# A change to a kernel

A Trainium2 kernel in raw Bass. Each change is traced through the code before it is run; then its result is given, and at the end why.

## The inputs

The reference program's inputs, by name, type and shape:

~~~text
L0_attn_x: float32 [8, 256, 128]
L0_attn_wq_sem: float32 [128, 64]
L0_attn_wk_sem: float32 [128, 64]
L0_attn_wq_geo: float32 [128, 64]
L0_attn_wk_geo: float32 [128, 64]
L0_attn_wv: float32 [128, 128]
L0_attn_wo: float32 [128, 128]
L0_attn_k_sem_null: float32 [64]
L0_attn_k_geo_null: float32 [64]
L0_attn_v_null: float32 [128]
L0_ffn_attn_norm_w: float32 [128]
L0_ffn_ffn_norm_w: float32 [128]
L0_ffn_qkv_w: float32 [128, 1536]
L0_ffn_qkv_b: float32 [1536]
L0_ffn_proj_w: float32 [1024, 128]
L0_ffn_proj_b: float32 [128]
L0_ffn_attn_sink: float32 [16]
L0_ffn_gate_w: float32 [128, 32]
L0_ffn_gate_b: float32 [32]
L0_ffn_W_up: float32 [32, 128, 256]
L0_ffn_W_down: float32 [32, 128, 128]
~~~

## The kernel

This version passes the check below. Parts that the changes do not touch are left out, as marked.

~~~python
import math
from contextlib import ExitStack
import numpy as np
import concourse.bass as bass
from concourse import mybir
ACT = mybir.ActivationFunctionType
ALU = mybir.AluOpType
AX = mybir.AxisListType
F32 = mybir.dt.float32
F32R = mybir.dt.float32r
BF16 = mybir.dt.bfloat16
U32 = mybir.dt.uint32
I32 = mybir.dt.int32
BATCH, T, D = 8, 256, 128
P = 128
TILES = BATCH * T // P
# ... lines 17 to 22 left out
HD = 4
VD = 8
E, TOPK, DFF = 32, 4, 128
# ... lines 26 to 28 left out
ROUNDS = BATCH // 2
UNITS = 2 * 2 * 4
# ... lines 31 to 34 left out
assert TOKENS * TOPK // P + E - 1 <= NBLOCKS
# ... lines 36 to 63 left out
T_ONE = T_IOTA16 + TILES
# ... lines 65 to 70 left out
def shape_constants():
# ... lines 72 to 80 left out
    ffn = rotary(angle, DH ** -0.5, sign) + rotary(angle, 1.0, sign)
# ... lines 82 to 86 left out
    mid = rotary(angle, HD ** -0.5, sign) + rotary(angle, 1.0, sign)
# ... lines 88 to 92 left out
    sixteen = np.tile(np.arange(TILES, dtype=f32) * P, (P, 1))
    table = np.concatenate(ffn + mid + [np.eye(P, dtype=f32), head, iota, blocks, part, region, sixteen,
# ... lines 95 to 98 left out
    before = (query < key).astype(f32)
# ... lines 100 to 106 left out
    def at(self, name, value):
        return self.sems[name], value + self.past[name]
ATTENTION_SIGNALS = dict(
# ... lines 110 to 115 left out
    base_ready=(1, 0), x1_ready=(2, 2), square_ready=(2, 0), rms_step=(4, 0), h2_ready=(2, 0), h2T_ready=(2, 0),
    gate_step=(10, 0), pick_step=(8, 0), pick_ready=(2, 0), picked=(2, 0), place_step=(8, 0),
    top_shift=(2, 0), top_exp=(2, 0), sent0=(32, 0), sent1=(32, 0), sent2=(32, 0), sent3=(32, 0), placed=(2, 0),
    gathered0=(0, 64), gathered1=(0, 64), combined=(0, 8), settled=(0, 1), )
PRIMED = ("exp_done", "pT_ready", "pT1_ready", "yraw_ready", "scores_full", "x1_ready", "place_step", "picked", "placed")
# ... lines 121 to 124 left out
HOLD_US = dict(turn_x=(0.6, 1.0), rope=(1.6, 1.5), value=(0.6, 2.5), null=(0.4, 0.8), weigh=(1.0, 1.0), result=(0.3, 16.5),
               turn_p0=(0.65, 1.5), turn_p1=(0.65, 4.0), turn_r=(0.4, 2.5), project=(2.0, 1.0), turn_h=(0.4, 2.0),
               gate=(0.3, 0.8), place=(0.3, 0.8))
# ... lines 128 to 135 left out
class Frame:
    def __init__(self, now, steps, weigh):
        self.now, self.steps, self.weigh = now, steps, weigh
    def unit(self, lag):
        for k, s in self.now:
            if lag <= s < UNITS + lag:
                return k, s - lag
        return None
class Layer:
    def __init__(self, ffn, signals):
        self.ffn, self.signals = ffn, signals
        self.ropes = QB + KB if ffn else 2
        self.width = DH if ffn else VD
        self.values = KV * DH if ffn else P
        self.lag = lag = 1 if ffn else 2
        self.blocks = ["k0", "q0", "q1", "k1"] + [f"q{n}" for n in range(2, QB)] if ffn else ["k0", "q0"]
        rope = [("rope", i) for i in range(self.ropes)]
        value = [("value", 0), ("value", 1)]
        self.front = [("turn_x", 0)] + (rope[:8] + value[:1] + rope[8:] + value[1:] if ffn else
                                        rope + value + [("null", 0), ("null", 1)])
        at = [4, 5, 5, 6, 6, 6, 7, 8, 9, 9, 10, 10, 10] if ffn else [4, 5, 5, 6, 6, 7, 7]
# ... lines 157 to 163 stand in the diff
                steps[4 * lt + 13].append((0, "gate", lt))
                steps[4 * lt + 16].append((0, "place", lt))
        for ahead in (1, 2):
            for step, slot in zip(self.front, at):
                steps[8 * (ahead - 1) + slot].append((ahead,) + step)
        self.plan = []
        self.now, self.until, self.last = 0.0, [0.0] * SIDE, [None] * SIDE
        self.side = [self.bank_for(kind, self.freed_by(0, 0, kind, arg)) for kind, arg in self.front]
        self.turned, self.result = {}, {}
        n = len(self.front)
        for f in range(UNITS * (ROUNDS - 1) + self.slots):
            now = [(k, f - UNITS * k) for k in range(ROUNDS) if 0 <= f - UNITS * k < self.slots]
            todo = [(k, step) for k, s in now for step in steps[s] if not step[0] or 2 * k + step[0] < BATCH]
            frame = Frame(now, [], None)
            todo.sort(key=lambda what: (what[1][0] == 0, what[1][1] == "place"))
            todo = todo[0:1] + sorted(todo[1:], key=lambda what: (what[1][1] == "place", what[1][0] != 0))
            self.now = max(self.now + SCORES_US, FRAME_US * f)
            for k, step in todo[0:1]:
                n = self.step(frame, k, step, n)
            if frame.unit(lag + 1):
                k, s = frame.unit(lag + 1)
                if ffn:
                    frame.weigh = n
                    self.side.append(self.bank_for("weigh", ("yraw_ready", UNITS * k + s + 1)))
# ... lines 188 to 190 left out
            if frame.unit(lag):
                k, s = frame.unit(lag)
                self.turned[k, s] = [self.bank_for("turn_p0", ("pT_ready", UNITS * k + s + 1))]
                if s // 4 % 2:
                    self.turned[k, s].append(
                        self.bank_for("turn_p1", ("pT1_ready", UNITS // 2 * k + 4 * (s // 8) + s % 4 + 1)))
            for k, step in todo[1:]:
                n = self.step(frame, k, step, n)
            self.plan.append(frame)
        assert n == BATCH * ATTENTION_SIGNALS["misc_full"][0 if ffn else 1]
    def step(self, frame, k, step, n):
        ahead, kind, arg = step
        frame.steps.append((k, step, n))
        self.side.append(self.bank_for(kind, self.freed_by(k, 2 * k + ahead, kind, arg)))
# ... lines 205 to 212 left out
    def freed_by(self, k, b, kind, arg):
# ... lines 214 to 221 left out
        if kind == "turn_r":
# ... lines 223 to 229 left out
        return "place_step", 4 * (4 * k + arg) + 1
def build(nc, x, table, masks, ffn_w, mid_w, columns, rows, w_up, w_down, out):
# ... lines 232 to 237 left out
    with ExitStack() as ctx:
# ... lines 239 to 245 left out
        xr = sb("xr", [P, TILES * D])
# ... lines 247 to 303 left out
        idxf = sb("idxf", [P, TOPK])
        experts_of = sb("experts_of", [P, TILES, TOPK])
        place_of = sb("place_of", [P, TILES, TOPK])
        ntop = sb("ntop", [P, 1])
        etop = sb("etop", [P, TOPK])
        esum = sb("esum", [P, 1])
        wtop = sb("wtop", [P, TILES, TOPK])
        picks = sb("picks", [P, TOPK, E])
# ... lines 312 to 314 left out
        picked = sb("picked", [P, E], BF16)
        earlier = sb("earlier", [P, E], BF16)
        rank = sb("rank", [P, E])
        ranks = sb("ranks", [P, TOPK, E])
        place = sb("place", [P, TOPK])
        row_at = sb("row_at", [P, 4, TOPK], U32)
        first_at = sb("first_at", [P, E])
        matched = sb("matched", [P, 4 * TOPK, E])
        moved = sb("moved", [P, 4 * TOPK])
        answer_at = sb("answer_at", [P, TILES, TOPK], U32)
        answer = sb("answer", [P, 2, 2, TOPK, D])
        nb_more = sb("nb_more", [E, TILES])
# ... lines 327 to 337 left out
        last_answers = shared[:, 0:TILES * TOPK * D].rearrange("p (t k d) -> p t k d", t=TILES, k=TOPK)
# ... lines 339 to 346 left out
        loaded_third = sem("loaded_third")
        cleared = sem("cleared")
        permuted = sem("permuted")
        pads_zero = sem("pads_zero")
        tail_gathered = [sem(f"tail_gathered{n}") for n in range(TILES)]
        tail_step = sem("tail_step")
        blanked = [sem(f"blanked{n}") for n in range(4)]
        prep = sem("prep")
        phase_done = sem("phase_done")
        stored = sem("stored")
        mid_sems = {s: sem(f"mid_{s}") for s, n in ATTENTION_SIGNALS.items() if n[1]}
        ffn_sems = {s: sem(f"ffn_{s}") for s, n in ATTENTION_SIGNALS.items() if n[0]}
        expert_sems = {s: sem(f"expert_{s}") for s in EXPERT_SIGNALS}
        layers = [Layer(True, Signals(ffn_sems, {s: primed(s) for s in ffn_sems})),
                  Layer(False, Signals(mid_sems, {s: primed(s) for s in mid_sems})),
                  Layer(True, Signals(ffn_sems, {s: primed(s) + int(BATCH * ATTENTION_SIGNALS[s][0])
                                                 for s in ffn_sems}))]
# ... lines 364 to 382 stand in the diff
        def take(L, steps, front_step, tail_step):
            for k, (ahead, kind, arg), use in steps:
                misc = side_of(L, use)
                if ahead:
                    front_step(2 * k + ahead, ahead % 2, misc, use, kind, arg)
                else:
                    tail_step(k, misc, use, kind, arg)
        def first_front(L, front_step):
            for n, (kind, arg) in enumerate(L.front):
                front_step(0, 0, side_of(L, n), n, kind, arg)
        def at_slot(frame, slots):
            for k, s in frame.now:
                for n, slot in enumerate(slots):
                    if s == slot:
                        yield k, n
        def ahead_at(frame, slot):
            for k, s in frame.now:
# ... lines 400 to 402 left out
        def fetches_at(frame):
            for k, s in frame.now:
                if k < ROUNDS - 1:
# ... lines 406 to 427 left out
        def _(sp):
# ... lines 429 to 452 left out
            load(stream[:, 4:TILES, :], tokens[:, 4:TILES, :], loaded_third)
# ... lines 454 to 458 left out
            def attention(L):
                if L.ffn:
                    if L is layers[0]:
                        sp.dma_start(routed[E * REGION:XROWS, :].rearrange("(p r) d -> p (r d)", p=P),
                                     nothing[:, 0:D]).then_inc(pads_zero, 16)
                S = L.signals
                def spread_rows(k, lt):
                    tile, par = 4 * k + lt, lt % 2
                    turn = 2 * k + lt // 2
                    sp.wait_ge(*S.at("rT_ready", tile + 1))
                    if later(k) or lt > 1:
                        sp.wait_ge(*S.at(f"r_loaded{par}", (32 if L.ffn else 16) * turn))
                    if L.ffn:
                        sp.dma_start(turned[par], rT[:, par, 0:P]).then_inc(S[f"rT_stored{par}"], 16)
                    else:
                        sp.dma_start(turned_both[par], rT[:, par, :].unsqueeze(1).broadcast_to([H, VD, 2 * P]))\
                            .then_inc(S[f"rT_stored{par}"], 16)
                    sp.wait_ge(*S.at(f"rT_stored{par}", 16 * (turn + 1)))
                    if later(k) or lt > 1:
                        sp.wait_ge(*S.at("yT_ready", tile - 1))
                    if L.ffn:
                        for side in range(2):
                            rows_of = turned[par].rearrange("(g s n) q -> s g (n q)", s=2, n=2)[side]
                            sp.dma_start(spread[DH * side:DH * side + DH, par, :].rearrange("p (g c) -> p g c", g=G),
                                         rows_of.unsqueeze(0).broadcast_to([DH, G, 2 * P]))\
                                .then_inc(S[f"r_loaded{par}"], 16)
                    else:
                        sp.dma_start(spread[:, par, 0:2 * P], turned_both[par].rearrange("h d q -> (h d) q"))\
                            .then_inc(S[f"r_loaded{par}"], 16)
                def load_experts(e, down):
                    W = moe[layers.index(L) // 2]
                    two = slice(e, e + 2)
                    if down:
                        sp.dma_start(by_expert[:, two, 2 * DFF:EW], w_down[two].rearrange("e f d -> f e d"))\
                            .then_inc(W["w_loaded"], 16)
                    else:
                        sp.dma_start(by_expert[:, two, 0:2 * DFF], w_up[two].rearrange("e d f -> d e f"))\
# ... lines 496 to 502 stand in the diff
                body()
            def experts(number):
                S = moe[number]
                L = layers[2 * number]
                for n in range(4):
                    sp.wait_ge(*L.signals.at(f"sent{n}", BATCH * 32))
                sp.wait_ge(pads_zero, 16)
                sp.wait_ge(*S.at("plan_step", 7))
                def store(g):
                    sp.wait_ge(*S.at("y_ready", g + 1))
                    sp.dma_start(answers[P * GROUP * g:P * GROUP * (g + 1), :].rearrange("(b p) d -> p b d", p=P),
                                 ey[:, g % YSLOTS, :, :]).then_inc(S[f"y_stored{g % YSLOTS}"], 16)
                for g in range(NGROUPS):
                    blocks = range(BY_POOL, GROUP)
                    rows = [sp.value_load(block_rows[0:1, GROUP * g + b:GROUP * g + b + 1], min_val=0,
                                          max_val=XROWS - P) for b in blocks]
                    if g >= XSLOTS:
                        sp.wait_ge(*S.at("x_full", g - XSLOTS + 1))
                    for b, at in zip(blocks, rows):
                        sp.dma_start(rows_in[:, g % XSLOTS, b, :], routed[bass.ds(at, P), :])\
                            .then_inc(S[f"x_loaded{g % XSLOTS}"], 16)
                    if g >= XSLOTS:
                        store(g - XSLOTS)
                for g in range(NGROUPS - XSLOTS, NGROUPS):
                    store(g)
            sp.wait_ge(cleared, 1)
            program(sp, attention, experts)
# ... lines 530 to 535 left out
        def _(pe):
            pe.wait_ge(loaded_first, 16 * LOADS[0])
            pe.wait_ge(prep, 16)
            def attention(L):
                S = L.signals
# ... lines 541 to 543 left out
                def front_step(b, par, misc, use, kind, i):
# ... lines 545 to 558 left out
                    elif kind == "value":
                        if not later(b) and L is layers[0]:
# ... lines 561 to 568 left out
                def tail_step(k, misc, use, kind, arg):
# ... lines 570 to 572 left out
                    if kind == "turn_r":
# ... lines 574 to 584 left out
                    elif kind == "turn_h":
                        pe.wait_ge(*S.at("h2_ready", tile + 1))
# ... lines 587 to 590 left out
                    elif kind == "place":
                        pe.wait_ge(*S.at("pick_ready", tile + 1))
                        pe.matmul(misc[:, 0:E], mk[:, B_BEFORE:B_BEFORE + P], picked[:, :], start=True, stop=False)
                        last = pe.matmul(misc[:, 0:E], mk[:, B_ONE:B_ONE + P], earlier[:, :], start=False, stop=True)
                    last.then_inc(S["misc_full"], 1)
                def ffn_scores(k, s, half):
# ... lines 597 to 599 left out
                    if half == 0:
                        if later(k) or s > 1:
                            pe.wait_ge(*S.at("exp_done", UNITS * k + s - 1))
# ... lines 603 to 617 left out
                def mid_scores(k, s, half):
                    b, j, lt, g = 2 * k + s // 8, s // 8, s // 4, s % 4
                    if half == 0:
                        if later(k) or s > 1:
                            pe.wait_ge(*S.at("exp_done", UNITS * k + s - 1))
# ... lines 623 to 646 left out
                def turn_probs(k, s):
                    lt = s // 4
                    pe.wait_ge(*S.at("exp_done", UNITS * k + s + 1))
# ... lines 650 to 656 left out
                def weigh(k, s, use):
                    b, j, lt, g = 2 * k + s // 8, s // 8, s // 4, s % 4
                    pe.wait_ge(*S.at("pT_ready", UNITS * k + s + 1))
# ... lines 660 to 685 left out
                def body():
                    for frame in L.plan:
                        if frame.unit(0):
                            k, s = frame.unit(0)
                            scores(k, s, 0)
                        take(L, frame.steps[0:1], front_step, tail_step)
                        if frame.unit(0):
                            scores(k, s, 1)
                        if frame.unit(L.lag + 1):
                            k, s = frame.unit(L.lag + 1)
                            use = frame.weigh
                            weigh(k, s, use)
                        if frame.unit(L.lag):
                            k, s = frame.unit(L.lag)
                            turn_probs(k, s)
                        take(L, frame.steps[1:], front_step, tail_step)
                body()
# ... lines 703 to 708 stand in the diff
                pe.matmul(ps[0:E, BANK_HT, 0:NBLOCKS], mk[0:E, B_UPTO:B_UPTO + E], nb[:, 0:NBLOCKS],
                          start=True, stop=True)
                pe.matmul(ps[:, BANK_XT, 256:256 + E], nb[:, :], mk[0:E, B_BEFORE:B_BEFORE + E],
                          start=True, stop=True).then_inc(S["end_full"], 1)
                pe.wait_ge(*S.at("end_step", 2))
                pe.matmul(ps[:, BANK_Y, 0:2 * NBLOCKS], ones, chosen[:, :, :].rearrange("e a b -> e (a b)"),
                          start=True, stop=True).then_inc(S["plan_full"], 1)
                pe.wait_ge(*S.at("plan_step", 7))
                pe.wait_ge(*S.at("w_loaded", 16 * E))
                def offset(g, b):
                    c = GROUP * g + b
                    return pe.value_load(block_w[0:1, c:c + 1], min_val=0, max_val=(E - 1) * EW)
                def turn_rows(g):
                    pe.wait_ge(*S.at(f"x_loaded{g % XSLOTS}", 16 * (GROUP - BY_POOL) * (g // XSLOTS + 1)))
                    pe.wait_ge(*S.at(f"x_pooled{g % XSLOTS}", 16 * BY_POOL * (g // XSLOTS + 1)))
                    if g >= 1:
                        pe.wait_ge(*S.at("xT_ready", g))
# ... lines 726 to 728 left out
                def ups(g, at, ahead):
# ... lines 730 to 732 left out
                    for b in range(GROUP):
# ... lines 734 to 736 left out
                        if ahead is not None and b in (1, 3):
                            ahead.append(offset(g + 1, b // 2))
# ... lines 739 to 758 left out
                for g in range(NGROUPS + 1):
# ... lines 760 to 765 left out
                    if more:
                        at[g + 2].append(offset(g + 2, 2))
                    if g < NGROUPS:
                        turn_h(g)
                    if more:
                        at[g + 2].append(offset(g + 2, 3))
                    if g >= 1:
                        downs(g - 1, at[g - 1])
            program(pe, attention, experts)
        @block.vector
        def _(dve):
# ... lines 777 to 781 left out
            dve.memset(earlier[:, :], 0.0).then_inc(prep, 1)
# ... lines 783 to 800 left out
            def attention(L):
                S = L.signals
# ... lines 803 to 806 left out
                def moments(b):
# ... lines 808 to 810 left out
                    dve.tensor_scalar(powers[:, 0, :], mv[:, :, 1], EPS, None, ALU.add).then_inc(S["pow_ready"], 1)
                    if L.ffn:
                        dve.tensor_scalar(powers[:, 1, :], mv[:, :, 1], 1.0 + EPS, EPS * EPS, ALU.mult, ALU.add)\
# ... lines 814 to 829 left out
                def front_step(b, par, misc, use, kind, i):
                    if kind == "rope":
# ... lines 832 to 844 left out
                        for n, to in enumerate((rot_a, rot_b)):
                            src, angle = misc[:, n * T:(n + 1) * T], tb[:, t0 + n * T:t0 + (n + 1) * T]
                            if L.ffn:
# ... lines 848 to 850 left out
                                last = dve.scalar_tensor_tensor(to[:, i % 2, :], src, bias, angle, ALU.add, ALU.mult)
# ... lines 852 to 854 left out
                        if L.ffn and is_key:
# ... lines 856 to 858 left out
                            dve.tensor_tensor(keyT[:, par, kb, :], rot_a[:, i % 2, :], rot_b[:, i % 2, :], ALU.add)\
                                .then_inc(S["k_ready"], 1)
                    elif kind == "value":
# ... lines 862 to 864 left out
                        if L.ffn:
                            dve.tensor_tensor(v[:, par, i, :], misc[:, 0:KV * DH], row[:, R_BV:R_BV + KV * DH],
                                              ALU.add).then_inc(S["v_ready"], 1)
# ... lines 868 to 881 left out
                def row_max(k, s):
                    lt, g = s // 4, s % 4
                    dve.wait_ge(*S.at("scores_full", UNITS * k + s + 1))
                    dve.tensor_reduce(top1[:, s % 2, :], score_view(L, s, lt), AX.X, ALU.max, negate=True)\
                        .then_inc(S["rowmax"], 1)
                    dve.wait_ge(*S.at("rowmax", UNITS * k + s + 1))
                    dve.tensor_tensor(shift[:, lt % 2, 4 * g:4 * g + 4], top1[:, s % 2, :],
                                      negated(lt)[:, 4 * g:4 * g + 4], ALU.min).then_inc(S["shift_ready"], 1)
                def copy_pT(k, s):
                    dve.wait_ge(*S.at("pT_full", UNITS * k + s + 1))
                    dve.tensor_copy(pT[:, s % 2, 0, :], ps[:, BANK_SIDE + L.turned[k, s][0][0], :]).then_inc(S["pT_ready"], 1)
                def sink_shift(k, lt):
                    dve.wait_ge(*S.at("shift_ready", UNITS * k + 4 * lt + 4))
                    dve.tensor_tensor(sshift[:, lt % 2, :], shift[:, lt % 2, :], negated(lt), ALU.subtract)\
                        .then_inc(S["sink_shift"], 1)
                def normaliser(k, lt):
                    tile = 4 * k + lt
                    dve.wait_ge(*S.at("exp_done", UNITS * k + 4 * lt + 4))
                    dve.wait_ge(*S.at("sink_exp", tile + 1))
                    dve.tensor_tensor(by_head(denom[:, lt % 2, :]), by_head(total[:, lt % 2, :]),
                                      rows_by_head(L, sexp[:, lt % 2, :]), ALU.add)\
# ... lines 903 to 907 left out
                def tail_step(k, misc, use, kind, arg):
                    if kind not in ("project", "gate", "place"):
# ... lines 910 to 914 left out
                    if kind == "project" and L.ffn:
                        dve.tensor_tensor(x1[:, :], misc[:, 0:D], base[:, lt // 2, lt % 2, :], ALU.add)\
                            .then_inc(S["x1_ready"], 1)
                        dve.wait_ge(*S.at("x1_ready", tile + 1))
                        dve.scalar_tensor_tensor(xt, x1[:, :], 0.5, xt, ALU.mult, ALU.add)
                    elif kind == "project":
                        dve.tensor_tensor(xt, misc[:, 0:D], xt, ALU.add).then_inc(S["x1_ready"], 1)
                    elif kind == "gate":
                        G0 = 5 * tile
                        dve.wait_ge(*S.at("place_step", 4 * tile))
                        dve.tensor_tensor(gl[:, :], misc[:, 0:E], row[:, R_GB:R_GB + E], ALU.add)\
# ... lines 926 to 933 left out
                        dve.tensor_copy(idxf[:, :], idx[:, 0:TOPK]).then_inc(S["gate_step"], 1)
                        dve.wait_ge(*S.at("gate_step", G0 + 4))
                        shape = [P, TOPK, E]
# ... lines 937 to 939 left out
                    elif kind == "place":
                        G0 = 4 * tile
                        shape = [P, TOPK, E]
                        dve.wait_ge(*S.at("pick_step", 4 * tile + 4))
                        dve.tensor_tensor(rank[:, :], misc[:, 0:E], tb[:, T_BASE:T_BASE + E], ALU.add)\
                            .then_inc(S["place_step"], 1)
                        dve.wait_ge(*S.at("place_step", G0 + 1))
                        dve.tensor_tensor(ranks[:, :, :], picks[:, :, :], rank[:, :].unsqueeze(1).broadcast_to(shape),
                                          ALU.mult).then_inc(S["place_step"], 1)
                        dve.wait_ge(*S.at("place_step", G0 + 2))
                        dve.wait_ge(*S.at("placed", tile))
                        dve.tensor_reduce(place[:, :], ranks[:, :, :], AX.X, ALU.add).then_inc(S["place_step"], 1)
                        dve.wait_ge(*S.at("place_step", G0 + 3))
                        if later(k):
                            dve.wait_ge(*S.at(f"sent{lt}", 64 * k))
                        dve.tensor_copy(row_at[:, lt, :], place[:, :]).then_inc(S["place_step"], 1)
                def combine(b, par):
                    dve.wait_ge(*S.at(f"gathered{par}", 64 * (b - par) + 128))
                    for n in range(TOPK):
                        for t in range(2):
# ... lines 960 to 963 left out
                            dve.scalar_tensor_tensor(xt, answer[:, par, t, n, :], w, xt, ALU.mult, ALU.add)\
# ... lines 965 to 974 left out
                first_front(L, front_step)
                if L is layers[0]:
                    dve.wait_ge(loaded_third, 16 * LOADS[2])
                    dve.wait_ge(loaded_second, 16 * LOADS[1])
                def body():
                    for frame in L.plan:
                        take(L, frame.steps[0:1], front_step, tail_step)
                        if frame.unit(0):
                            k, s = frame.unit(0)
                            row_max(k, s)
                        for kk, lt in at_slot(frame, (4, 8, 12, 16)):
                            sink_shift(kk, lt)
                        for b, par in ahead_at(frame, 1 if L.ffn else 2):
                            moments(b)
                        if frame.unit(L.lag):
                            k, s = frame.unit(L.lag)
                            copy_pT(k, s)
# ... lines 992 to 998 stand in the diff
                                combine(b, par)
                            statistics(b)
                            dve.wait_ge(*S.at("stats", 2 * b + 2))
                body()
            def experts(number):
                S = moe[number]
                count = ps[0:E, BANK_XT, 0:NBLOCKS]
                end = ps[0:E, BANK_HT, 0:NBLOCKS]
                plan = ps[:, BANK_Y, 0:2 * NBLOCKS].rearrange("p (a b) -> p a b", a=2)
                block = tb[:, T_CID:T_CID + NBLOCKS]
                dve.wait_ge(*S.at("count_full", 1))
                dve.memset(earlier[:, :], 0.0)
                dve.tensor_tensor(nb_more[:, :], count[:, 0:TILES], tb[0:E, T_IOTA16:T_IOTA16 + TILES], ALU.is_gt)\
                    .then_inc(S["nb_step"], 1)
                dve.wait_ge(*S.at("nb_step", 1))
                dve.tensor_reduce(nb_one[:, :], nb_more[:, :], AX.X, ALU.add).then_inc(S["nb_step"], 1)
                dve.wait_ge(*S.at("nb_step", 2))
# ... lines 1016 to 1026 left out
                dve.scalar_tensor_tensor(block_row[:, :], block, 0.0, plan[:, 1, :], ALU.add, ALU.subtract)\
# ... lines 1028 to 1034 left out
                dve.scalar_tensor_tensor(region_row[:, :], plan[:, 0, :], float(REGION), block_row[:, :],
                                         ALU.mult, ALU.add).then_inc(S["plan_step"], 1)
# ... lines 1037 to 1039 left out
                dve.tensor_scalar(rows_at[:, :], region_row[:, :], float(E * REGION), tb[:, T_PART:T_PART + 1],
                                  ALU.min, ALU.add).then_inc(S["plan_step"], 1)
# ... lines 1042 to 1055 left out
                def find_answers(q, step):
                    tiles = slice(4 * q, 4 * q + 4)
                    shape = [P, 4 * TOPK, E]
                    if step == 0:
                        if q:
                            dve.wait_ge(*S.at("at_step", 3 * q))
                        mine = experts_of[:, tiles, :].rearrange("p t k -> p (t k)")
                        dve.tensor_tensor(matched[:, :, :], iota.unsqueeze(1).broadcast_to(shape),
                                          mine.unsqueeze(2).broadcast_to(shape), ALU.is_equal)\
                            .then_inc(S["at_step"], 1)
                    elif step == 1:
                        dve.wait_ge(*S.at("at_step", 3 * q + 1))
                        dve.tensor_tensor(matched[:, :, :], matched[:, :, :],
                                          first_at[:, :].unsqueeze(1).broadcast_to(shape), ALU.mult)\
                            .then_inc(S["at_step"], 1)
                    elif step == 2:
                        dve.wait_ge(*S.at("at_step", 3 * q + 2))
                        if q:
                            dve.wait_ge(*S.at("at_ready", q))
                        dve.tensor_reduce(moved[:, :], matched[:, :, :], AX.X, ALU.add).then_inc(S["at_step"], 1)
                    else:
                        dve.wait_ge(*S.at("at_step", 3 * q + 3))
                        dve.tensor_tensor(answer_at[:, tiles, :].rearrange("p t k -> p (t k)"),
                                          place_of[:, tiles, :].rearrange("p t k -> p (t k)"), moved[:, :], ALU.add)\
                            .then_inc(S["at_ready"], 1)
                for g in range(NGROUPS):
                    gated(g)
                    if 4 <= g < 20:
                        find_answers((g - 4) // 4, (g - 4) % 4)
                    copy_h(g)
                if number:
                    for b in range(BATCH):
                        for t in range(2):
                            dve.wait_ge(tail_gathered[2 * b + t], 16 * TOPK)
                        for n in range(TOPK):
                            for t in range(2):
                                tile = 2 * b + t
                                if n:
                                    dve.wait_ge(tail_step, 8 * b + 2 * n + t - 1)
                                xt = xr[:, tile * P:(tile + 1) * P]
                                last = dve.scalar_tensor_tensor(xt, last_answers[:, tile, n, :], wtop[:, tile, n:n + 1],
                                                                xt, ALU.mult, ALU.add)
                                last.then_inc(tail_step, 1)
            program(dve, attention, experts)
        @block.scalar
        def _(act):
# ... lines 1102 to 1111 left out
            def attention(L):
                S = L.signals
# ... lines 1114 to 1121 left out
                def exps(k, s):
                    lt, g = s // 4, s % 4
                    act.wait_ge(*S.at("shift_ready", UNITS * k + s + 1))
# ... lines 1125 to 1133 left out
                def copy_pT1(k, s):
                    act.wait_ge(*S.at("pT_full", UNITS * k + s + 1))
# ... lines 1136 to 1150 left out
                def tail_step(k, misc, use, kind, arg):
                    lt = arg
                    tile = 4 * k + lt
                    if kind == "turn_r":
# ... lines 1155 to 1167 left out
                    elif kind == "gate":
                        act.wait_ge(*S.at("top_shift", tile + 1))
                        act.activation(etop[:, :], top8[:, 0:TOPK], ACT.Exp, bias=ntop[:, :], accum_out=esum[:, :])\
                            .then_inc(S["top_exp"], 1)
                first_front(L, front_step)
                def blank_next(k, lt):
                    if k:
                        act.wait_ge(blanked[lt], 16 * k)
                    to = routed[0:E * REGION, :].rearrange("(e t r) d -> t e (r d)", e=E, t=TILES)
                    to = to[4 * k + lt:4 * k + lt + 1].rearrange("o e (c n) -> (o e) c n", n=BLANK)
                    act.dma_start(to, nothing[0:E, :].unsqueeze(1).broadcast_to([E, STRIPE // BLANK, BLANK]))\
                        .then_inc(blanked[lt], 16)
                def body():
                    for frame in L.plan:
                        if L is layers[0]:
                            for k, lt in at_slot(frame, (2, 6, 10, 14)):
                                blank_next(k, lt)
                        take(L, frame.steps[0:1], front_step, tail_step)
# ... lines 1186 to 1196 left out
                        for kk, lt in at_slot(frame, (4, 8, 12, 16)):
                            sink_exp(kk, lt)
# ... lines 1199 to 1201 left out
                        take(L, frame.steps[1:], front_step, tail_step)
                body()
            def experts(number):
                S = moe[number]
                def copy_x(g):
                    act.wait_ge(*S.at("x_full", g + 1))
                    if g >= 2:
                        act.wait_ge(*S.at("up_full", g - 1))
                    act.activation(eT[:, g % 2, :, :], ps[:, BANK_XT, :].rearrange("p (b d) -> p b d", b=GROUP),
                                   ACT.Copy, scale=col[:, C_W2:C_W2 + 1]).then_inc(S["xT_ready"], 1)
                def silu(g):
                    act.wait_ge(*S.at("up_full", g + 1))
                    if g >= 2:
                        act.wait_ge(*S.at("h_ready", g - 1))
                    up = ps[:, BANK_UP + 2 * (g % 2):BANK_UP + 2 * (g % 2) + 2, :]\
                        .rearrange("p a (b f) -> p (a b) f", b=2)
                    act.activation(sg[:, g % 2, :, :], up[:, :, DFF:2 * DFF], ACT.Silu).then_inc(S["sg_ready"], 1)
                def copy_y(g):
                    act.wait_ge(*S.at("y_full", g + 1))
                    if g >= YSLOTS:
                        act.wait_ge(*S.at(f"y_stored{g % YSLOTS}", 16 * (g // YSLOTS)))
                    act.activation(ey[:, g % YSLOTS, :, :], ps[:, BANK_Y + g % 2, :].rearrange("p (b d) -> p b d", b=GROUP),
                                   ACT.Copy, scale=0.5).then_inc(S["y_ready"], 1)
                copy_x(0)
                copy_x(1)
                silu(0)
                for g in range(NGROUPS + 1):
                    if g + 2 < NGROUPS:
                        copy_x(g + 2)
                    if g + 1 < NGROUPS:
                        silu(g + 1)
                    if g >= 1:
                        copy_y(g - 1)
            program(act, attention, experts)
        @block.gpsimd
        def _(pool):
# ... lines 1238 to 1240 left out
            def attention(L):
                S = L.signals
                def front_step(b, par, misc, use, kind, i):
                    if kind == "rope" and L.ffn and L.blocks[i][0] == "q":
# ... lines 1245 to 1247 left out
                        pool.tensor_tensor(qT[:, par, block_of(L, i), :], rot_a[:, i % 2, :], rot_b[:, i % 2, :], ALU.add)\
                            .then_inc(S["q_ready"], 1)
                    if kind == "rope" and not L.ffn:
# ... lines 1251 to 1253 left out
                        if i == 0:
                            pool.tensor_tensor(kT[:, :], rot_a[:, 0, :], rot_b[:, 0, :], ALU.add)\
                                .then_inc(S["kT_ready"], 1)
                        else:
                            pool.tensor_tensor(qT[:, par, 0, :], rot_a[:, 1, :], rot_b[:, 1, :], ALU.add)\
                                .then_inc(S["q_ready"], 1)
                def residual_base(b, par):
# ... lines 1261 to 1263 left out
                    for t in range(2):
                        last = pool.tensor_tensor(base[:, par, t, :], xn[:, t, :], row[:, R_PB:R_PB + D], ALU.add)
# ... lines 1266 to 1283 left out
                def rms_norm(k, lt):
                    tile = 4 * k + lt
                    pool.wait_ge(*S.at("square_ready", tile + 1))
                    pool.tensor_tensor(msq_eps[:, :], msq[:, :], eps[:, :], ALU.add).then_inc(S["rms_step"], 1)
# ... lines 1288 to 1292 left out
                        pool.wait_ge(*S.at(f"sent{lt}", 64 * k))
                    pool.tensor_tensor(row_out[:, lt, :], x1[:, :], rms[:, 0:1].broadcast_to([P, D]), ALU.mult)\
                        .then_inc(S["h2_ready"], 1)
                def pick(k, lt):
                    tile = 4 * k + lt
                    step = 4 * tile
                    pool.wait_ge(*S.at("top_exp", tile + 1))
                    pool.tensor_tensor(rsum[:, :], esum[:, :], minus_one[:, :], ALU.pow)\
                        .then_inc(S["pick_step"], 1)
                    pool.wait_ge(*S.at("gate_step", 5 * tile + 5))
                    pool.tensor_tensor(pairs[:, :, :], picks[:, 0:2, :], picks[:, 2:4, :], ALU.add)\
                        .then_inc(S["pick_step"], 1)
                    pool.wait_ge(*S.at("pick_step", step + 2))
                    if later(k) or lt > 0:
                        pool.wait_ge(*S.at("picked", tile))
                    pool.tensor_tensor(picked[:, :], pairs[:, 0, :], pairs[:, 1, :], ALU.add)\
                        .then_inc(S["pick_ready"], 1)
                    pool.tensor_copy(experts_of[:, tile:tile + 1, :].rearrange("p t k -> p (t k)"), idxf[:, :])\
# ... lines 1311 to 1328 stand in the diff
                def normalise(k, lt):
                    tile, par = 4 * k + lt, lt % 2
                    turn = 2 * k + lt // 2
                    n = H * DH if L.ffn else P
                    y, r = yraw[:, par, 0:n], spread[:, par, 0:n]
                    pool.wait_ge(*S.at(f"r_loaded{par}", (32 if L.ffn else 16) * (turn + 1)))
                    pool.wait_ge(*S.at("yraw_ready", UNITS * k + 4 * lt + 4 if L.ffn else tile + 1))
                    pool.wait_ge(*S.at("x1_ready", tile))
                    if not L.ffn:
                        pool.tensor_tensor(nully[:, :], spread[:, par, P:2 * P], null_v[:, 0:1].broadcast_to([P, P]), ALU.mult)\
                            .then_inc(S["null_step"], 1)
                        pool.wait_ge(*S.at("null_step", 2 * tile + 1))
                        pool.tensor_tensor(y, y, nully[:, :], ALU.add).then_inc(S["null_step"], 1)
                        pool.wait_ge(*S.at("null_step", 2 * tile + 2))
                    pool.tensor_tensor(yT[:, 0:n], y, r, ALU.mult).then_inc(S["yT_ready"], 1)
                def fetch(c, par, part):
                    for j in part:
                        t, n = j // TOPK, j % TOPK
# ... lines 1347 to 1356 left out
                first_front(L, front_step)
                if not L.ffn:
                    for g in range(G):
                        spread_keys(0, 0, g)
                        fetch(1, 1, range(2 * g, 2 * g + 2))
                def body():
                    for frame in L.plan:
                        for kk, lt in at_slot(frame, [4 * lt + 9 for lt in range(4)]):
                            normalise(kk, lt)
                        for b, par in ahead_at(frame, 2):
                            root(b)
                        if L.ffn:
                            for b, par in ahead_at(frame, 6):
                                residual_base(b, par)
                        take(L, frame.steps, front_step, tail_step)
                        if L.ffn:
                            for kk, lt in at_slot(frame, (11, 15, 19, 23)):
# ... lines 1374 to 1382 stand in the diff
                                    spread_keys(b, par, g)
                            for c, par, j in fetches_at(frame):
                                if j == 0:
                                    pool.wait_ge(*S.at("combined", 8 * (c - 1)))
                                fetch(c, par, (j,))
                if L is layers[0]:
                    pool.wait_ge(loaded_second, 16 * LOADS[1])
                body()
            def experts(number):
                S = moe[number]
                L = layers[2 * number]
                for n in range(4):
                    pool.wait_ge(*L.signals.at(f"sent{n}", BATCH * 32))
                pool.wait_ge(pads_zero, 16)
                pool.wait_ge(*S.at("plan_step", 7))
                for g in range(NGROUPS):
                    for b in range(BY_POOL):
                        c = GROUP * g + b
                        if g >= XSLOTS and b == 0:
                            pool.wait_ge(*S.at("x_full", g - XSLOTS + 1))
                        pool.indirect_dma_start(
                            rows_in[:, g % XSLOTS, b, :], None, routed,
                            bass.IndirectOffsetOnAxis(rows_at[:, c:c + 1], 0)).then_inc(S[f"x_pooled{g % XSLOTS}"], 16)
                if number:
                    for n in range(YSLOTS):
                        pool.wait_ge(*S.at(f"y_stored{n}", 16 * (NGROUPS // YSLOTS)))
                    pool.wait_ge(*S.at("at_ready", 4))
                    pool.wait_ge(*S.at("y_full", NGROUPS))
                    for tile in range(TILES):
                        for n in range(TOPK):
                            pool.indirect_dma_start(
                                last_answers[:, tile, n, :], None, answers,
                                bass.IndirectOffsetOnAxis(answer_at[:, tile, n:n + 1], 0))\
                                .then_inc(tail_gathered[tile], 16)
            program(pool, attention, experts)
# ... lines 1418 to 1452 left out
~~~

## The check

Each version is built for the chip and then run in the instruction-level simulator with its race detector on. The run must end, and the outputs must be finite and agree with the reference within bounds. A version can fail by a data race, a semaphore race, a deadlock, NaN or inf, wrong values, a read of memory that it has not written, or a refusal by the build. The simulator fills memory that was never written with NaN and refuses most reads of bytes that still belong to an earlier tile.

## Change 1, to the kernel above

~~~diff
--- before.py
+++ after.py
@@ -157,7 +157,7 @@
         self.slots = UNITS + (17 if ffn else 7)
         steps = [[] for _ in range(self.slots)]
         for lt in range(4):
-            steps[4 * lt + 6].append((0, "turn_r", lt))
+            steps[4 * lt + (5 if ffn and lt == 3 else 6)].append((0, "turn_r", lt))
             steps[4 * lt + 10].append((0, "project", lt))
             if ffn:
                 steps[4 * lt + 12].append((0, "turn_h", lt))
@@ -364,19 +364,16 @@
         moe = [Signals(expert_sems, {s: 0 for s in expert_sems}), Signals(expert_sems, EXPERT_SIGNALS)]
         LOADS = 15, 11, 5
         ENGINES = 5
-        PHASES = ("ffn0", "experts0", "mid", "ffn1", "experts1")
         def phase(eng, n):
             eng.drain().then_inc(phase_done, 1)
             eng.wait_ge(phase_done, ENGINES * (n + 1))
         def program(eng, attention, experts):
             attention(layers[0])
+            experts(0)
             phase(eng, 0)
-            experts(0)
+            attention(layers[1])
             phase(eng, 1)
-            attention(layers[1])
-            phase(eng, 2)
             attention(layers[2])
-            phase(eng, 3)
             experts(1)
         def side_of(L, use):
             return ps[:, BANK_SIDE + L.side[use][0], :]
@@ -496,7 +493,7 @@
                             .then_inc(W["w_loaded"], 16)
                 def body():
                     for f, frame in enumerate(L.plan):
-                        for kk, lt in at_slot(frame, [4 * lt + 6 for lt in range(4)]):
+                        for kk, lt in at_slot(frame, [4 * lt + 5 + (lt < 3 or not L.ffn) for lt in range(4)]):
                             spread_rows(kk, lt)
                         if L.ffn and 8 <= f < 8 + E:
                             load_experts((f - 8) // 2 * 2, f % 2)
@@ -703,6 +700,7 @@
             def experts(number):
                 S = moe[number]
                 ones = tb[0:E, T_ONE:T_ONE + P]
+                pe.wait_ge(*layers[2 * number].signals.at("picked", TILES))
                 pe.matmul(ps[0:E, BANK_XT, 0:NBLOCKS], earlier[:, :], mk[:, B_ONE:B_ONE + NBLOCKS],
                           start=True, stop=True).then_inc(S["count_full"], 1)
                 pe.wait_ge(*S.at("nb_step", 3))
@@ -992,7 +990,7 @@
                         take(L, frame.steps[1:], front_step, tail_step)
                         for b, par in ahead_at(frame, 2):
                             norm(b)
-                        for kk, lt in at_slot(frame, (5, 9, 13, 17)):
+                        for kk, lt in at_slot(frame, (5, 9, 13, 16 if L.ffn else 17)):
                             normaliser(kk, lt)
                         for b, par in ahead_at(frame, 0 if L.ffn else 1):
                             if not L.ffn:
@@ -1311,18 +1309,18 @@
                         .then_inc(S["pick_step"], 1)
                     pool.tensor_tensor(wtop[:, tile:tile + 1, :].rearrange("p t k -> p (t k)"), etop[:, :],
                                        rsum[:, 0:1].broadcast_to([P, TOPK]), ALU.mult).then_inc(S["pick_step"], 1)
+                def account(k, lt):
+                    tile = 4 * k + lt
+                    pool.wait_ge(*S.at("place_step", 4 * tile + 4))
+                    pool.wait_ge(*S.at("pick_ready", tile + 1))
+                    pool.wait_ge(*S.at("pick_step", 4 * tile + 4))
+                    pool.wait_ge(*S.at("h2_ready", tile + 1))
+                    if L is layers[0]:
+                        pool.wait_ge(blanked[lt], 16 * (k + 1))
+                    pool.tensor_tensor(earlier[:, :], earlier[:, :], picked[:, :], ALU.add).then_inc(S["picked"], 1)
+                    pool.tensor_copy(place_of[:, tile:tile + 1, :].rearrange("p t k -> p (t k)"), place[:, :])\
+                        .then_inc(S["placed"], 1)
                 def send(k, lt, n):
-                    tile = 4 * k + lt
-                    if n == 0:
-                        pool.wait_ge(*S.at("place_step", 4 * tile + 4))
-                        pool.wait_ge(*S.at("pick_ready", tile + 1))
-                        pool.wait_ge(*S.at("pick_step", 4 * tile + 4))
-                        pool.wait_ge(*S.at("h2_ready", tile + 1))
-                        if L is layers[0]:
-                            pool.wait_ge(blanked[lt], 16 * (k + 1))
-                        pool.tensor_tensor(earlier[:, :], earlier[:, :], picked[:, :], ALU.add).then_inc(S["picked"], 1)
-                        pool.tensor_copy(place_of[:, tile:tile + 1, :].rearrange("p t k -> p (t k)"), place[:, :])\
-                            .then_inc(S["placed"], 1)
                     pool.indirect_dma_start(
                         routed, bass.IndirectOffsetOnAxis(row_at[:, lt, n:n + 1], 0),
                         row_out[:, lt, :], None).then_inc(S[f"sent{lt}"], 16)
@@ -1374,9 +1372,16 @@
                                 rms_norm(kk, lt)
                             for kk, lt in at_slot(frame, (14, 18, 22, 26)):
                                 pick(kk, lt)
+                            for kk, lt in at_slot(frame, [4 * lt + 17 for lt in range(4)]):
+                                account(kk, lt)
                             for n in range(TOPK):
                                 for kk, lt in at_slot(frame, [4 * lt + 17 + n for lt in range(4)]):
-                                    send(kk, lt, n)
+                                    if kk < ROUNDS - 1 or lt != 2:
+                                        send(kk, lt, n)
+                            for kk, lt in at_slot(frame, [UNITS + 13]):
+                                if kk == ROUNDS - 1:
+                                    for n in range(TOPK):
+                                        send(kk, 2, n)
                         if not L.ffn:
                             for g in range(G):
                                 for b, par in ahead_at(frame, 5 + g):
~~~

### Trace

1. The hunks, in order.
 - Layer plan: for ffn, `turn_r` of lt 3 moves from slot 18 to 17. It touches a side bank, `rT` and `rT_ready`.
 - `program`: the phases between ffn0 and experts0 and between ffn1 and experts1 go, and `PHASES` goes. `phase_done` now serves n = 0 and 1 only.
 - SP: `spread_rows` for lt 3 in ffn moves to slot 17.
 - PE experts: a new wait on `picked` at TILES.
 - DVE: `normaliser` for lt 3 in ffn moves from 17 to 16.
 - Pool: `account` is split out of `send`. It touches `earlier`, `place_of`, `picked` and `placed`.
 - Pool: `account` is called at 17, 21, 25 and 29. The sends of round 3, lt 2 move to slot 29.

2. Plan slots. `steps[17]` receives gate lt 1 (4+13) first, then `turn_r` lt 3, since the loop runs over lt. Every engine takes steps from the same `L.plan` with the same `use`, so PE, DVE and ACT agree on order and bank. The count of steps is unchanged, so `assert n == ...` is unaffected. `turn_r` slots are 6, 10, 14, 17, still ascending, so `rT_ready` counts stay in tile order. Lines 205 to 229, the bank choice and most of `freed_by`, are left out. The chosen banks cannot be recomputed.

3. Can `turn_r` at 17 find its divisor? DVE emits `sink_shift` for slot 16 before `take(L, frame.steps[1:]...)`, and `normaliser` lt 3 after it, in the same frame 16. `normaliser` waits `exp_done` at 16k+16 and `sink_exp` at tile+1. ACT issues exp of s = 15 in frame 15 and `sink_exp` in frame 16, ahead of its own `steps[1:]`. ACT therefore needs only DVE work that precedes `normaliser`. PE frame 16 work needed by DVE's `steps[1:]` waits on pool `pick` (slot 14) or `rms_norm` (slot 15). No cycle appears. `turn_r` follows in frame 17.

4. SP at slot 17. The list gives 6, 10, 14 and 12+5+0 = 17 for ffn, and 18 for mid. It waits `rT_ready` at tile+1 and `yT_ready` at tile-1, the latter from `normalise` of lt 1 at slot 13. Pool consumes `r_loaded1` at slot 21. For round 0, tile 3: turn = 1, `r_loaded1` ≥ 32 before the new `turned` write, and the pool waits for 64. These values match the old ones.

5. `account` against the old `send(n == 0)`. Slots 17, 21, 25, 29 are the same ones, and `account` precedes the sends in each frame. All five waits moved with it, `blanked` included. At most one (k, lt) hits each of these slots, because the next round stands 16 slots back. For k = 0, lt 0: `place_step` ≥ 4, add, copy, then send n = 0. A middle trip (k = 1, lt 2, tile 6): `place_step` ≥ 28 at slot 25, then sends at 25 to 28.

6. Delayed sends. For kk = 3, lt 2 the guard `kk < ROUNDS - 1 or lt != 2` skips 25 to 28. Slot UNITS + 13 = 29 lies below slots = 33, so all four are issued. `sent2` reaches 4·4·16 = 256 = BATCH·32. `row_at[:, 2, :]` and `row_out[:, 2, :]` are next rewritten in layers[2], which lies behind the `sent2` wait and two phases. Their sources were waited for in `account(3, 2)` at slot 25, earlier on the same queue. So no send is lost and none is early.

7. `phase_done`: phase 0 waits for 5, phase 1 for 10. An engine adds its second increment only after seeing 5, so no increment can stand in for another. Experts0 lies before phase 0 and mid after it. Layer 2 lies after phase 1. The reuse of `by_expert`, `answers`, `routed`, `place_of` and `earlier` between layers remains separated as before.

8. The removed barrier, PSUM side. PE's first experts write goes to `BANK_XT`, then `BANK_HT`. Could DVE or ACT still be reading an attention bank? PE waits `picked` at 16. The last `account` waits `place_step` at 64, and DVE's place of tile 15 (slot 28) is its last PSUM user. It follows all row maxima, projections and copies on a strict FIFO. For ACT, pool `pick` of tile 15 waited `top_exp` at 16, which follows every ACT copy and exp. The Trainium skill (PSUM page) makes any same-bank, same-quadrant overlap an error. Here the chain ACT/DVE → Pool → PE closes it. `BANK_UP` and `BANK_Y` come later on PE.

9. The count matmul reads `earlier`. The add that raises `picked` is its last writer, and 16 adds are counted. For layers[2] the past includes the primed part plus 8·2 = 16, so the wait is for the second set. DVE's `memset(earlier)` waits `count_full`, so it follows both the pool adds and the PE read.

10. `routed`. SP and Pool in experts both wait `sent0`..`sent3` at 256, `pads_zero` and `plan_step` 7. The blanking DMAs were waited for in `account` before the sends, so an SP read after `sent` follows them. PE waits `w_loaded` at 16·32, and SP issued those loads in attention. SP's wait on `sent` needs nothing later from SP, so there is no deadlock.

11. Per-tile tables read by DVE: `experts_of` and `wtop` are covered, since DVE place waited `pick_step` at 4·tile+4. `place_of` is different. Its copy raises `placed`, and DVE place of tile 15 waits only for `placed` at 15, which covers tiles 0 to 14. PE's new wait is on `picked`, raised by the instruction before that copy. Does anything order tile 15's copy before `find_answers(3, 3)` at g = 19?

12. Following it: after the copy, the pool issues sends, waits for all `sent` counts and `plan_step`, and then issues the gathers. DVE at g = 19 uses what PE produced from rows waited on `x_pooled` and turned. So the path is copy → later pool DMA → `x_pooled` → PE → DVE. In time it is far apart. The weak link is compute followed by DMA on the same engine without a wait on `placed`. The Trainium skill's GPSIMD page warns that consecutive Pool instructions are no barrier between the Q7 cores. Whether the race detector counts this link as an order is not printed. DVE lines 1016 to 1055 are partly left out and could hold a wait. This is a possible race, not a certain one.

13. SBUF aliases. `shared` lies in left-out lines. Expert buffers written by ACT, and `rows_in`, are touched only after `plan_step` 7 and all `sent` counts, when attention readers are done by the chain of step 8. DVE's planning writes run while the last sends read `row_out` and `row_at`, and neither is among the planning outputs printed.

14. Weighing: slots, banks by use, counts and phases hold, and PE's `picked` wait carries the removed barrier for PSUM and `earlier`. The riskiest new access is DVE's read of `place_of` for tile 15. It is covered by the pool's queue order into the gathers, `x_pooled`, and PE's wait `pe.wait_ge(*S.at(f"x_pooled{g % XSLOTS}", ...))`. A race there is the main alternative. The forecast is a pass.

Verdict before the run: it passes the check (chance of passing: 69 in 100).

### Result

The version failed with a data race.

~~~text
RaceCondition: Single-core race (core 0)
READ(place_of) without proper synchronization with prior op WRITE(place_of) which is Pool instruction #325, but this READ is only synchronized with Pool instructions through #324.
Prior Instruction I-20907 :  PL TensorCopy out=[dt.float32@place_of_set+60:[[64, 128], [1, 4]]] in=[dt.float32@place_set:[[4, 128], [1, 4]]]  update:S[ffn_placed]++1
Current Instruction I-14869 : DVE TensorTensor wait:S[expert_at_step]>=12 out=[dt.uint32@answer_at_set+48:[[64, 128], [1, 16]]] in=[dt.float32@place_of_set+48:[[64, 128], [1, 16]], dt.float32@moved_set:[[16, 128], [1, 16]]] op=AluOpType.add  update:S[expert_at_ready]++1
~~~

## Trying a fix

Steps 11 and 12 found this: the Pool TensorCopy of tile 15, #325, writes `place_of` and raises `ffn_placed`; the DVE read behind `expert_at_step` 12 is ordered only through #324. The repair needs a DVE wait on `placed` at TILES, ahead of both expert passes' reads.

~~~diff
--- before.py
+++ after.py
@@ -1005,4 +1005,5 @@
                 plan = ps[:, BANK_Y, 0:2 * NBLOCKS].rearrange("p (a b) -> p a b", a=2)
                 block = tb[:, T_CID:T_CID + NBLOCKS]
+                dve.wait_ge(*layers[2 * number].signals.at("placed", TILES))
                 dve.wait_ge(*S.at("count_full", 1))
                 dve.memset(earlier[:, :], 0.0)
~~~

The wait counts tile 15's copy, so every later DVE read of `place_of` follows all 16 copies. The count is that of `at("placed", tile)` one tile on, with the primed part and the first layer's 16 included. Pool's last copy needs nothing from DVE's expert code, so no deadlock appears. A second fault beyond g = 19, in left-out buffers or in the second expert pass, remains the main risk, but the printed orders hold. Chance of passing: 86 in 100.

The patched version passed the check.

The run confirms that the patched version passes in the simulator; it was not run on a chip. The patch cures the race by naming the copy's own increment. It orders slightly more than needed: DVE's first planning writes, such as `nb_more`, now also wait for the last copy, though `count_full` already holds them behind the add issued just before it. The same wait could stand directly before the `place_of` read in `find_answers`. All of the change is kept.

## Why change 1 failed

A wait on an instruction's semaphore proves that instruction and what was ordered before it, not a later one on the same queue. PE's wait on `picked` therefore ends at the add in `account`. The Trainium skill's GPSIMD page says that completion gates whatever waits on the instruction's semaphore and does not hold back the next Pool instruction, so a gather issued later does not prove the copy. Before the change, Pool's `drain` and the wait on `phase_done` protected the read. On a chip many DMAs and waits lie between, so whether wrong data would appear is unclear.

The trace in hindsight. Step 12 went wrong, and step 14 after it. Step 11 had the right question and the right counts. Step 12 then built "copy → later pool DMA → `x_pooled` → PE → DVE" and called the race possible. Step 14 let "the pool's queue order into the gathers" cover the read, which assumed that issue order proves completion. The warning quoted in step 12 denies that for Pool instructions.

The printed code was enough to see the danger. `x_pooled` is raised by the DMA, not by the copy. No printed wait asked for `placed` at TILES. The only printed event that vouched for the last copy was Pool's `drain` in the removed `phase`. The possible wait in left-out lines was a side doubt and not what closed the step. The race was the finding and should have led the forecast.

Other counts recheck: the moved steps at slot 17, the last `account` at 29, DVE's last place at 28, `sent2` at 256, and g = 19 for `find_answers(3, 3)`.

To carry over. A wait on the instruction before it, or, for a compute write, on a DMA merely issued after it, does not cover it.
